# A change to a kernel

A Trainium2 kernel in raw Bass. Each change is traced through the code before it is run; then its result is given, and at the end why.

## The inputs

From the reference program:

~~~python
kernel_name = 'mk_gnn_resnorm_d4_gnn_r64_ef5f40'
~~~

The reference program's inputs, by name, type and shape:

~~~text
x: float32 [50000, 256]
src: int32 [12500]
dst: int32 [12500]
edge_attr_8: float32 [12500, 8]
edge_weight: float32 [12500]
L0_gnn_eps: float32 [1]
L0_gnn_W1: float32 [256, 256]
L0_gnn_b1: float32 [256]
L0_gnn_g1: float32 [256]
L0_gnn_be1: float32 [256]
L0_gnn_W2: float32 [256, 256]
L0_gnn_b2: float32 [256]
L0_gnn_g2: float32 [256]
L0_gnn_be2: float32 [256]
L1_gnn_W: float32 [4, 256, 64]
L1_gnn_a: float32 [4, 1, 128]
L2_gnn_Wq: float32 [256, 256]
L2_gnn_Wk: float32 [256, 256]
L2_gnn_Wv: float32 [256, 256]
L2_gnn_Wo: float32 [256, 256]
L3_gnn_W: float32 [256, 256]
L3_gnn_att_src: float32 [4, 64]
L3_gnn_att_dst: float32 [4, 64]
L3_gnn_bias: float32 [256]
~~~

## The kernel

This version passes the check below. Parts that the changes do not touch are left out, as marked.

~~~python
from contextlib import ExitStack
import concourse.bass as bass
import concourse.mybir as mybir
import numpy as np
F32 = mybir.dt.float32
I32 = mybir.dt.int32
BF16 = mybir.dt.bfloat16
F32R = mybir.dt.float32r
ALU = mybir.AluOpType
ACT = mybir.ActivationFunctionType
X = mybir.AxisListType.X
N, F, E = 50000, 256, 12500
P = 125
T = E // P
CH = 4 * P
NCH = N // CH
# ... lines 17 to 19 left out
H1, C1 = 4, 64
# ... lines 21 to 24 left out
FA = F + 8
# ... lines 26 to 30 left out
    def value(self, scale, offset=0):
# ... lines 32 to 43 left out
    def __init__(self, eng, sem, base=0):
        self.eng, self.sem, self.base, self.n = eng, sem, base, 0
# ... lines 46 to 64 left out
        uses = {}
# ... lines 66 to 79 left out
class Phase:
# ... lines 81 to 84 left out
    def sb(self, name, shape, dt=F32):
        return self.ctx.enter_context(self.nc.sbuf_tensor(f"{self.name}_{name}", shape, dt))
    def ps(self, name, shape, dt=F32):
        return self.ctx.enter_context(self.nc.psum_tensor(f"{self.name}_{name}", shape, dt))
    def sem(self, name):
        s = self.nc.alloc_semaphore(f"{self.name}_{name}")
        self.sems.append(s)
        return s
# ... lines 93 to 110 left out
    ph = Phase(nc, "setup")
    s_dma, s_g, s_g2, s_v = ph.sem("dma"), ph.sem("masks"), ph.sem("iota"), ph.sem("steps")
    s_w = ph.sem("wrow")
# ... lines 114 to 190 left out
                ch.step(dve.tensor_scalar(part[:, :], part[:, :], env["ident"][0:3, n:n + 1], None, ALU.mult))
# ... lines 192 to 199 left out
def histogram(nc, env):
    ph = Phase(nc, "hist")
    hot = ph.sb("hot", [P, 2, 2, 2, 256], BF16)
    count = ph.sb("count", [128, 2, 2, 256])
    incl = ph.sb("incl", [128, 2, 2, 256])
    tot = ph.sb("tot", [128, 4])
# ... lines 206 to 208 left out
    acc = ph.ps("acc", [128, 2, 512])
    off = ph.ps("off", [128, 512])
    s_hot, s_used = ph.pair("hot"), ph.pair("used")
    s_v, s_all, s_tot, s_off, s_one = ph.sem("steps"), ph.sem("counted"), ph.sem("totals"), ph.sem("offsets"), ph.sem("ones")
# ... lines 213 to 215 left out
    with nc.Block() as block:
# ... lines 217 to 252 left out
        def _(pe):
# ... lines 254 to 265 left out
            mm = pe.matmul(acc[:, 1, :], env["ident_bf"][:, :], env["zrow"][:, :], start=False, stop=True,
                           skip_group_check=True)
# ... lines 268 to 278 left out
def rank(nc, env, d):
    ph = Phase(nc, "rank")
# ... lines 281 to 296 left out
    rows = ph.ps("rows", [128, 4, 128])
# ... lines 298 to 302 left out
        ph.sem(n) for n in ("hot", "keyb", "table", "hotT", "counted", "transposed", "looked", "same_before", "found",
                            "place", "xc", "gram", "seed", "ones"))
    x_v = d["x"].rearrange("(c p j) f -> c p j f", p=P, j=4)
    h_v = env["H"].rearrange("(c p j) f -> c p j f", p=P, j=4)
    with nc.Block() as block:
# ... lines 308 to 323 left out
        def _(act):
# ... lines 325 to 343 left out
            def scale(at):
# ... lines 345 to 353 left out
        def _(dve):
# ... lines 355 to 383 left out
            def places(at):
# ... lines 385 to 387 left out
                wait(dve, s_scat[s], at.uses(RING, 16))
                wait(dve, s_scat2[s], at.uses(RING, 16))
# ... lines 390 to 400 left out
        def _(pe):
# ... lines 402 to 448 left out
            pe.matmul(gram[:, 1, 0:128], upper[:, :], env["ident"][:, :], start=False, stop=True, skip_group_check=True).then_inc(s_lower, 1)
            pe.wait_ge(s_lower, 1)
        @block.gpsimd
        def _(pool):
            rows_of_edges = Rows(ph, pool, E)
            def put(at):
# ... lines 455 to 457 left out
                    rows_of_edges.scatter(env["sorted"][key], place[:, s, key:key + 1], recs[:, s, :], done[s])
            run_unrolled(pool, [(0, put)], T)
            for s in range(RING):
                pool.wait_ge(s_scat[s], 16 * (T // RING))
                pool.wait_ge(s_scat2[s], 16 * (T // RING))
    ph.end()
# ... lines 464 to 470 stand in the diff
    first = ph.sb("first", [P, 2, 128])
    rows = ph.ps("rows", [128, 2, 128])
    s_dma, s_v, s_m, s_t, s_n = ph.sem("loads"), ph.sem("steps"), ph.sem("minus"), ph.sem("rows"), ph.sem("first")
    with nc.Block() as block:
        @block.sync
        def _(sp):
            sp.wait_ge(s_m, 1)
            for key in range(2):
                sp.dma_start(env["srec"][key][:, :, :], env["sorted"][key].rearrange("(p t) r -> p t r", p=P)).then_inc(s_dma, 16)
                sp.dma_start(nxt[0:P - 1, key, :], env["sorted"][key].rearrange("(p t) r -> p t r", p=P)[1:P, 0, 0:2]).then_inc(s_dma, 16)
        @block.vector
        def _(dve):
            ch = Chain(dve, s_v)
# ... lines 484 to 490 stand in the diff
                ch.step(dve.tensor_scalar(lead[:, 0:T], k, k[:, 0:1], None, ALU.is_equal))
                ch.step(dve.memset(lead[:, T:T + 1], 0.0))
                ch.step(dve.tensor_tensor(meta["lead_end"][:, :], lead[:, 0:T], lead[:, 1:T + 1], ALU.subtract))
                ch.step(dve.tensor_tensor(ends[:, 0:T - 1], k[:, 0:T - 1], k[:, 1:T], ALU.not_equal))
                ch.step(dve.tensor_tensor(ends[:, T - 1:T], k[:, T - 1:T], nxt[:, key, key:key + 1], ALU.not_equal))
                ch.step(dve.tensor_tensor(tmp[:, 0:T], ends[:, :], lead[:, 0:T], ALU.mult))
                ch.step(dve.tensor_tensor(emit[:, 0:T], ends[:, :], tmp[:, 0:T], ALU.subtract))
                ch.step(dve.tensor_scalar(emit[:, T:T + 1], ends[:, T - 1:T], 1.0, None, ALU.subtract))
                ch.step(dve.tensor_tensor(emit[:, T:T + 1], emit[:, T:T + 1], lead[:, T - 1:T], ALU.mult))
                ch.step(dve.tensor_scalar(emit[:, T:T + 1], emit[:, T:T + 1], 1.0, None, ALU.add))
                ch.step(dve.tensor_copy(meta["emit"][:, :], emit[:, :]))
# ... lines 502 to 504 left out
                ch.step(dve.tensor_scalar(tmp[:, :], emit[:, :], -float(DROP), float(DROP), ALU.mult, ALU.add))
# ... lines 506 to 508 left out
                dve.tensor_copy(first[:, key, :], k[:, 0:1].broadcast_to([P, 128])).then_inc(s_n, 1)
# ... lines 510 to 512 left out
                ch.step(dve.scalar_tensor_tensor(out=env["meta"][key]["carry"][:, :], in0=rows[0:P, key, 0:P], scalar=k[:, T - 1:T],
                                                 in1=env["after"][0:P, 0:P], op0=ALU.is_equal, op1=ALU.mult))
# ... lines 515 to 521 left out
def gin_edges(nc, env, d):
    ph = Phase(nc, "gin")
    meta, rec, gram, carry = env["meta"][0], env["srec"][0], env["gram"], env["meta"][0]["carry"]
    xd, xs = ph.sb("xd", [P, RING, F]), ph.sb("xs", [P, RING, F])
    msg, hs = ph.sb("msg", [P, RING, F]), ph.sb("hs", [P, RING, F])
    acc, lead = ph.sb("acc", [P, RING, F]), ph.sb("lead", [P, F])
    am, both, hrow = ph.sb("am", [P, RING, F]), ph.sb("both", [P, RING, F + 4]), ph.sb("hrow", [P, RING, F])
    cps = ph.ps("carried", [P, 512])
    s_d, s_s, s_sc = ([ph.sem(f"{n}{k}") for k in range(RING)] for n in ("dst_rows", "src_rows", "stored"))
    (s_msg, s_hs, s_acc, s_lead, s_am, s_row, s_both, s_gr, s_init, s_c) = (
        ph.sem(n) for n in ("message", "scaled", "summed", "lead_summed", "emitted", "rows_ready", "both", "gram",
                            "init", "carried"))
    with nc.Block() as block:
# ... lines 535 to 552 left out
        def _(act):
            def message(at):
# ... lines 555 to 557 left out
                act.wait_ge(s_d[s], at.uses(RING, 16, 16))
                wait(act, s_acc, at.count(1, 1 - RING))
                act.activation(msg[:, s, :], xd[:, s, :], ACT.Copy, scale=rec[:, at.col, 2]).then_inc(s_msg, 1)
            def scaled(at):
                s = at.slot(RING)
                act.wait_ge(s_s[s], at.uses(RING, 16, 16))
                wait(act, s_both, at.count(1, 1 - RING))
                act.activation(hs[:, s, :], xs[:, s, :], ACT.Copy, scale=env["onep"][0:P, :]).then_inc(s_hs, 1)
            run_stages(act, [(1, message), (1, scaled)], T + 1)
        @block.vector
        def _(dve):
            dve.memset(acc[:, RING - 1, :], 0.0).then_inc(s_init, 1)
            dve.memset(lead[:, :], 0.0).then_inc(s_init, 1)
            dve.memset(both[:, :, F:F + 4], 1.0).then_inc(s_init, 1)
            dve.wait_ge(s_init, 3)
            def add(at):
                s = at.slot(RING)
                wait(dve, s_am, at.count(1, 1 - RING))
                wait(dve, s_row, at.count(1, 1 - RING))
                if at.is_lead:
                    dve.wait_ge(s_lead, T)
                    dve.wait_ge(s_c, 1)
                    dve.tensor_tensor(acc[:, s, :], cps[:, 0:F], lead[:, :], ALU.add).then_inc(s_acc, 1)
                    return
                dve.wait_ge(s_msg, at.count(1, 1))
                wait(dve, s_acc, at.count(1))
                wait(dve, s_lead, at.count(1, 1 - RING))
                dve.scalar_tensor_tensor(out=acc[:, s, :], in0=acc[:, (s - 1) % RING, :], scalar=meta["same"][:, at.col],
                                         in1=msg[:, s, :], op0=ALU.mult, op1=ALU.add).then_inc(s_acc, 1)
            def keep_lead(at):
# ... lines 588 to 592 left out
                dve.scalar_tensor_tensor(out=lead[:, :], in0=acc[:, s, :], scalar=meta["lead_end"][:, at.col],
                                         in1=lead[:, :], op0=ALU.mult, op1=ALU.add).then_inc(s_lead, 1)
# ... lines 595 to 598 left out
                dve.tensor_scalar(am[:, s, :], acc[:, s, :], meta["emit"][:, at.col], None, ALU.mult).then_inc(s_am, 1)
            def rows(at):
# ... lines 601 to 606 left out
            def sums(at):
# ... lines 608 to 613 left out
        def _(pe):
            def carry_over(at):
                if at.is_lead:
                    pe.wait_ge(s_acc, T)
                    pe.matmul(cps[:, 0:F], carry[:, :], acc[:, (T - 1) % RING, :], start=True, stop=True).then_inc(s_c, 1)
# ... lines 619 to 630 left out
    ch.step(act.activation(out, tmp, ACT.Exp, scale=-0.5))
def moments(nc, env):
    ph = Phase(nc, "mom")
# ... lines 634 to 637 left out
    s_v, s_z, s_q, s_a, s_w = ph.sem("steps"), ph.sem("z"), ph.sem("sums"), ph.sem("rsqrt"), ph.sem("var")
# ... lines 639 to 686 left out
class At:
    def __init__(self, turn, unroll, a):
        self.turn, self.unroll, self.a = turn, unroll, a
    def count(self, per=1, plus=0):
        if isinstance(self.turn, int):
            return per * (self.turn * self.unroll + self.a) + plus
        return self.turn * (per * self.unroll) + (per * self.a + plus)
    def slot(self, ring):
        return self.a % ring
    def uses(self, ring, per=1, plus=0):
        if isinstance(self.turn, int):
            return per * ((self.turn * self.unroll + self.a) // ring) + plus
        return self.turn * (per * self.unroll // ring) + (per * (self.a // ring) + plus)
# ... lines 700 to 703 left out
    def is_lead(self):
        return isinstance(self.turn, int) and self.turn * self.unroll + self.a == T
def wait(eng, sem, value):
    if not (isinstance(value, int) and value <= 0):
        eng.wait_ge(sem, value)
RING = 4
def run_stages(eng, steps, total, tiles=100, unroll=RING, behind=4):
    most = max(lag for lag, _ in steps)
    head = unroll * -(-(most + behind) // unroll)
    for t in range(head):
        for lag, step in steps:
            if 0 <= t - lag < total:
                step(At(0, unroll, t - lag))
    with eng.Fori(head // unroll, tiles // unroll) as turn:
        for a in range(unroll):
            for lag, step in steps:
                step(At(turn, unroll, a - lag))
    for t in range(unroll * (tiles // unroll), total + most):
        for lag, step in steps:
            if 0 <= t - lag < total:
                step(At(0, unroll, t - lag))
def run_unrolled(eng, steps, total, ring=RING):
    most = max(lag for lag, _ in steps)
    for t in range(total + most):
        for lag, step in steps:
            if 0 <= t - lag < total:
                step(At(0, ring, t - lag))
# ... lines 731 to 739 left out
def row_moments(dve, rows, s_rows, st, s_st, mv, s_mv, q, neg, s_q, s_used, s_hold, counted=2):
    def stats(at):
        s = at.slot(RING)
        dve.wait_ge(s_rows, at.count(1, 1))
        wait(dve, s_mv, at.count(1, 1 - RING))
        dve.bn_stats(st[:, s, :], rows[:, s, :]).then_inc(s_st, 1)
    def aggregate(at):
        s = at.slot(RING)
        wait(dve, s_q, at.count(counted, counted - counted * RING))
        dve.wait_ge(s_st, at.count(1, 1))
        dve.sem_inc(s_hold, 1)
        dve.bn_aggr(mv[:, s, :], st[:, s, :]).then_inc(s_mv, 1)
    def last(at):
        s = at.slot(RING)
        dve.wait_ge(s_mv, at.count(1, 1))
        wait(dve, s_used, at.count(1, 1 - RING))
        dve.tensor_scalar(q[:, s, :], mv[:, s, 1:2], EPS, None, ALU.add).then_inc(s_q, 1)
        dve.tensor_scalar(neg[:, s, :], mv[:, s, 0:1], -1.0, None, ALU.mult).then_inc(s_q, 1)
    return stats, aggregate, last
def normalise(act, sem, at, s_q, q, lnq, r, neg, nm, rows, out, s_stored, s_out, kept=RING, landed=16):
    s, o = at.slot(RING), at.slot(kept)
    act.wait_ge(s_q, at.count(2, 2))
    ch = Chain(act, sem, at.count(3))
    rsqrt(act, ch, r[:, s, :], lnq[:, s, :], q[:, s, :])
    ch.step(act.activation(nm[:, s, :], neg[:, s, :], ACT.Copy, scale=r[:, s, :]))
    wait(act, s_stored[o], at.uses(kept, landed))
    act.activation(out[:, o, :], rows[:, s, :], ACT.Identity, bias=nm[:, s, :], scale=r[:, s, :]).then_inc(s_out, 1)
def mlp(nc, env):
    ph = Phase(nc, "mlp")
# ... lines 769 to 774 left out
    stats = ph.sb("stats", [128, KH, NCH, 6])
    mv = ph.sb("mv", [128, KH, 2])
# ... lines 777 to 779 left out
    s_t, s_hT, s_1, s_r, s_2, s_y, s_st = (ph.sem(n) for n in ("transposed", "hT", "y1", "r", "y2", "y2_copied", "stats"))
    s_v, s_a, s_w = ph.sem("steps"), ph.sem("rsqrt"), ph.sem("var")
# ... lines 782 to 896 left out
def nodes(nc, env, d):
    ph = Phase(nc, "nodes")
    J, HC, LONG = 2, CH // 2, 2 * RING
# ... lines 900 to 903 left out
    x3T, ex = ph.sb("x3T", [128, RING, KH, HC]), ph.sb("exp", [P, RING, J, F])
    el, v, out = ph.sb("elu", [P, RING, J, F]), ph.sb("v", [P, RING, J, F]), ph.sb("out", [P, RING, J, F])
    st, mv = ph.sb("stats", [P, RING, J, 6]), ph.sb("mv", [P, RING, J, 2])
    q, lnq, r, nm = (ph.sb(n, [P, RING, 3, J]) for n in ("q", "lnq", "r", "nm"))
# ... lines 908 to 911 left out
    (s_z, s_zp, s_u, s_q, s_r, s_nm, s_x1, s_x2, s_x3, s_t3, s_c3, s_xp, s_ex, s_el, s_v, s_q2, s_r2, s_out) = (
        ph.sem(n) for n in ("z", "zp", "u", "q", "r", "nm", "x1", "x2", "x3", "x3T", "x3T_copied", "xp", "exp", "elu", "v", "q2", "r2", "out"))
    s_st1, s_st2, s_mv1, s_mv2, c_ra, c_rb, s_hold, s_hold_p = (
        ph.sem(n) for n in ("stats1", "stats2", "mv1", "mv2", "rsqrt_a", "rsqrt_b", "hold", "hold_pool"))
# ... lines 916 to 1021 left out
            def add(at):
                s, c, b = at.slot(RING), at.slot(RING) // 2, at.slot(2)
                dve.wait_ge(s_zp, at.count(1, 1))
                dve.wait_ge(s_x[c], at.uses(RING, 32, 32))
                wait(dve, s_x1, at.count(J, J - J * RING))
                wait(dve, s_x2, at.count(J, J - J * RING))
                wait(dve, s_x3, at.count(J, J - J * RING))
                dve.tensor_tensor(u[:, s, :, :], zp[:, b, :, :], x[:, s, :, :], ALU.add).then_inc(s_u, 1)
# ... lines 1030 to 1093 left out
            def add(at):
                s = at.slot(RING)
                pool.wait_ge(s_el, at.count(1, 1))
                pool.wait_ge(s_x3, at.count(J, J))
                wait(pool, s_out, at.count(J, J - J * RING))
                pool.tensor_tensor(v[:, s, :, :], el[:, s, :, :], x3[:, at.slot(LONG), :, :], ALU.add).then_inc(s_v, 1)
            run_stages(pool, [(10, add), (5, first_two)], tiles, tiles, LONG, LONG)
    ph.end()
def gat_edges(nc, env, d):
    ph = Phase(nc, "gat")
    meta, carry = env["meta"][0], env["meta"][0]["carry"]
    w, ws, w_self = env["w_gat"], env["w_gat_s"], env["w_self"]
    HW = F + 2 * H1
    LONG = 2 * RING
    xd, xs = ph.sb("xd", [P, RING, F]), ph.sb("xs", [P, LONG, F])
    xT = ph.sb("xT", [128, RING, 4, P])
    low, hg, msg = ph.sb("low", [P, RING, HW]), ph.sb("hg", [P, RING, HW]), ph.sb("msg", [P, RING, F + H1])
    sc = ph.sb("scores", [P, RING, 4, H1])
    acc, lead = ph.sb("acc", [P, RING, F + H1]), ph.sb("lead", [P, F + H1])
    den, rr = ph.sb("den", [P, RING, H1]), ph.sb("rr", [P, RING, H1])
# ... lines 1114 to 1116 left out
    st, mv, q, lnq, r, nm = (ph.sb(n, [P, RING, k]) for n, k in (("st", 6), ("mv", 2), ("q", 2), ("lnq", 2), ("r", 2), ("nm", 2)))
    x3T = ph.sb("x3T", [128, RING, KH, P])
    xa = ph.sb("xa", [P, RING, FA])
    ex, el, v, out = (ph.sb(n, [P, RING, F]) for n in ("ex", "el", "v", "out"))
    neg, neg3 = ph.sb("neg", [P, RING, 1]), ph.sb("neg3", [P, RING, 1])
    st3, mv3, q3, lnq3, r3, nm3 = (ph.sb(n, [P, RING, k]) for n, k in (("st3", 6), ("mv3", 2), ("q3", 1), ("lnq3", 1), ("r3", 1), ("nm3", 1)))
    tp, hp = ph.ps("tp", [128, 2, 4, 128]), ph.ps("hp", [P, 2, 512])
    tp3, xp, cps = ph.ps("tp3", [128, 4, 128]), ph.ps("xp", [P, 2, 512]), ph.ps("cps", [P, 512])
# ... lines 1125 to 1131 left out
     s_hold) = (ph.sem(n) for n in names)
    stages, AHEAD = dict(unroll=LONG, behind=LONG), 3
    with nc.Block() as block:
# ... lines 1135 to 1167 left out
        def _(pe):
            def carry_over(at):
                if at.is_lead:
                    pe.wait_ge(s_acc, T)
                    pe.matmul(cps[:, 0:F + H1], carry[:, :], acc[:, (T - 1) % RING, :], start=True, stop=True).then_inc(s_c, 1)
# ... lines 1173 to 1184 left out
            def project(at):
# ... lines 1186 to 1192 left out
                for k in range(KH):
                    mm = pe.matmul(hp[:, b, F + H1:HW], xT[:, s, 2 + k, :], ws[:, k, :], start=(k == 0), stop=(k == 1),
                                   skip_group_check=True)
# ... lines 1196 to 1264 left out
        def _(dve):
# ... lines 1266 to 1304 left out
            def messages(at):
                s = at.slot(RING)
                dve.wait_ge(s_e, at.count(1, 1))
                dve.tensor_tensor(msg[:, s, 0:F].rearrange("p (h c) -> p h c", h=H1), hg[:, s, 0:F].rearrange("p (h c) -> p h c", h=H1),
                                  msg[:, s, F:F + H1].unsqueeze(2).broadcast_to([P, H1, C1]), ALU.mult).then_inc(s_m, 1)
            def add(at):
                s = at.slot(RING)
                wait(dve, s_hn, at.count(1, 1 - RING))
                wait(dve, s_den, at.count(1, 1 - RING))
                if at.is_lead:
                    dve.wait_ge(s_lead, T)
                    dve.wait_ge(s_c, 1)
                    dve.tensor_tensor(acc[:, s, :], cps[:, 0:F + H1], lead[:, :], ALU.add).then_inc(s_acc, 1)
                    return
                dve.wait_ge(s_m, at.count(1, 1))
                wait(dve, s_acc, at.count(1))
                wait(dve, s_lead, at.count(1, 1 - RING))
                dve.scalar_tensor_tensor(out=acc[:, s, :], in0=acc[:, (s - 1) % RING, :], scalar=meta["same"][:, at.col],
                                         in1=msg[:, s, :], op0=ALU.mult, op1=ALU.add).then_inc(s_acc, 1)
            @edges_only
            def keep_lead(at):
# ... lines 1326 to 1328 left out
                dve.scalar_tensor_tensor(out=lead[:, :], in0=acc[:, s, :], scalar=meta["lead_end"][:, at.col],
                                         in1=lead[:, :], op0=ALU.mult, op1=ALU.add).then_inc(s_lead, 1)
            def denominators(at):
# ... lines 1332 to 1335 left out
            def reciprocals(at):
# ... lines 1337 to 1340 left out
            def quotients(at):
# ... lines 1342 to 1352 left out
            def elus(at):
# ... lines 1354 to 1358 left out
            def residual(at):
                s, l = at.slot(RING), at.slot(LONG)
                dve.wait_ge(s_elu, at.count(1, 1))
                dve.wait_ge(s_s[l], at.uses(LONG, 16, 16))
                wait(dve, s_x3, at.count(1, 1 - RING))
                dve.scalar_tensor_tensor(out=u[:, s, :], in0=elu[:, s, :], scalar=-1.0, in1=xs[:, l, :],
                                         op0=ALU.add, op1=ALU.add).then_inc(s_u, 1)
            stats, aggregate, _ = row_moments(dve, u, s_u, st, s_st, mv, s_mv, q, neg, s_q, s_x3, s_hold, 3)
            def variances(at):
# ... lines 1368 to 1370 left out
                dve.tensor_scalar(q[:, s, 0:1], mv[:, s, 1:2], EPS, None, ALU.add).then_inc(s_q, 1)
                dve.tensor_scalar(q[:, s, 1:2], mv[:, s, 1:2], 1.0 + EPS, EPS * EPS, ALU.mult, ALU.add).then_inc(s_q, 1)
                dve.tensor_scalar(neg[:, s, :], mv[:, s, 0:1], -1.0, None, ALU.mult).then_inc(s_q, 1)
            def keep_xp(at):
                s, b = at.slot(RING), at.slot(2)
                dve.wait_ge(s_xp, at.count(1, 1))
                wait(dve, s_el, at.count(1, 1 - RING))
                wait(dve, s_w3[s], at.uses(RING, 16))
                dve.tensor_copy(xa[:, s, :], xp[:, b, 0:FA]).then_inc(s_xa, 1)
            def elus3(at):
                s = at.slot(RING)
                dve.wait_ge(s_ex, at.count(1, 1))
                wait(dve, s_v, at.count(1, 1 - RING))
                dve.scalar_tensor_tensor(out=el[:, s, :], in0=ex[:, s, :], scalar=1.0, in1=xa[:, s, 0:F],
                                         op0=ALU.min, op1=ALU.max).then_inc(s_el, 1)
            def residual3(at):
                s, l = at.slot(RING), at.slot(LONG)
                dve.wait_ge(s_el, at.count(1, 1))
                wait(dve, s_out, at.count(1, 1 - RING))
                dve.tensor_tensor(v[:, s, :], el[:, s, :], x3[:, l, :], ALU.add).then_inc(s_v, 1)
# ... lines 1391 to 1396 left out
def segment_max(nc, env, name, value, most, heads):
    ph = Phase(nc, name)
    meta, key = env["meta"][1], env["srec"][1][:, :, 1]
# ... lines 1400 to 1405 left out
    both, full = ph.sb("both", [P, 2, 2 * heads]), ph.sb("full", [P, 2, heads])
    rows = ph.ps("rows", [P, 2 * heads + 4, 128])
    s_v, s_ends, s_rows = ph.sem("steps"), ph.sem("ends"), ph.sem("rows")
    with nc.Block() as block:
# ... lines 1410 to 1417 left out
            ch.step(dve.tensor_scalar(cut[:, :], meta["same"][:, :], low, -low, ALU.mult, ALU.add))
# ... lines 1419 to 1439 left out
        def _(pe):
            pe.wait_ge(s_ends, 1)
            for n in range(2 * heads + 2):
                mm = pe.transpose(rows[:, n, 0:P], ends[:, n, 0:P], env["ident"][0:P, 0:P])
            mm.then_inc(s_rows, 1)
    ph.end()
class Sums:
    def __init__(self, ph, dve, meta, V, weights, acc, msg, lead, carried, heads):
        self.dve, self.meta, self.V, self.weights, self.heads = dve, meta, V, weights, heads
        self.acc, self.msg, self.lead, self.carried = acc, msg, lead, carried
        self.summed, self.sem_msg, self.sem_lead, self.sem_carry = (ph.sem(n) for n in ("summed", "messages", "lead_summed", "carried"))
    def messages(self, at):
        if at.is_lead:
# ... lines 1453 to 1462 stand in the diff
                          self.V[:, at.col, :].rearrange("p o (h c) -> p (o h) c", h=H),
                          a.unsqueeze(2).broadcast_to([P, H, F // H]), ALU.mult).then_inc(self.sem_msg, 1)
    def add(self, at):
        dve, s = self.dve, at.slot(RING)
        if at.is_lead:
            dve.wait_ge(self.sem_lead, T)
# ... lines 1469 to 1481 stand in the diff
        dve, s = self.dve, at.slot(RING)
        dve.wait_ge(self.summed, at.count(1, 1))
        wait(dve, self.sem_lead, at.count(1))
        dve.scalar_tensor_tensor(out=self.lead[:, :], in0=self.acc[:, s, :], scalar=self.meta["lead_end"][:, at.col],
                                 in1=self.lead[:, :], op0=ALU.mult, op1=ALU.add).then_inc(self.sem_lead, 1)
    def carry_over(self, pe, carry):
        pe.wait_ge(self.summed, T)
        pe.matmul(self.carried, carry[:, :], self.acc[:, (T - 1) % RING, :], start=True, stop=True).then_inc(self.sem_carry, 1)
def attention_scores(nc, env, V, score):
    ph = Phase(nc, "att1")
    meta, rec = env["meta"][1], env["srec"][1]
    xd, xs = ph.sb("xd", [P, RING, F]), ph.sb("xs", [P, RING, F])
# ... lines 1494 to 1496 left out
    tp, kq, vp = ph.ps("tp", [128, 2, 4, 128]), ph.ps("kq", [P, 2, 512]), ph.ps("vp", [P, 2, 512])
    s_d, s_s, s_o = ([ph.sem(f"{n}{k}") for k in range(RING)] for n in ("dst_rows", "src_rows", "kept"))
    s_t, s_xT, s_rest, s_p, s_qs, s_V, s_dot, c1, s_wr, s_wp = (
        ph.sem(n) for n in ("transposed", "xT", "xT_rest", "projected", "q", "v", "scored", "steps", "w_rounded", "w_parts"))
    pairs = ((0, 0), (0, 1), (1, 0))
    with nc.Block() as block:
        @block.gpsimd
        def _(pool):
            dram = Rows(ph, pool, N)
            def fetch(at):
                s = at.slot(RING)
                wait(pool, s_t, at.count(1, 1 - RING))
                wait(pool, s_o[s], at.uses(RING, 32))
# ... lines 1510 to 1513 left out
        def _(sp):
            def keep(at):
                s = at.slot(RING)
                sp.wait_ge(s_d[s], at.uses(RING, 16, 16))
                for a, n in CUTS:
                    sp.dma_start(env["D2"][at.col, a:a + n, :].rearrange("o p f -> (o p) f"), xd[a:a + n, s, :]).then_inc(s_o[s], 16)
# ... lines 1520 to 1523 left out
        def _(pe):
            pe.wait_ge(s_wp, 2)
            def turn_rows(at):
                s, b = at.slot(RING), at.slot(2)
                pe.wait_ge(s_d[s], at.uses(RING, 16, 16))
                pe.wait_ge(s_s[s], at.uses(RING, 16, 16))
# ... lines 1530 to 1547 left out
        def _(act):
# ... lines 1549 to 1553 left out
            def copy_out(at):
# ... lines 1555 to 1558 left out
                act.copy(V[:, at.col, :].rearrange("p o f -> p (o f)"), vp[:, b, 0:F]).then_inc(s_V, 1)
# ... lines 1560 to 1583 left out
def attention_sums(nc, env, d, V, score, most, ends):
    ph = Phase(nc, "att2")
    meta, carry, w_o, w_self = env["meta"][1], env["meta"][1]["carry"], env["w_o"], env["w_self"]
    W, LONG = F + H2, 2 * RING
    xd, msg, acc, lead = ph.sb("xd", [P, LONG, F]), ph.sb("msg", [P, RING, W]), ph.sb("acc", [P, RING, W]), ph.sb("lead", [P, W])
    den, rr = ph.sb("den", [P, RING, H2]), ph.sb("rr", [P, RING, H2])
    on, onT = ph.sb("on", [P, RING, F]), ph.sb("onT", [128, RING, KH, P])
    u, x3, x3T = ph.sb("u", [P, RING, F]), ph.sb("x3_xp", [P, LONG, F + FA]), ph.sb("x3T", [128, RING, KH, P])
    st, mv, neg, q, lnq, r, nm = (ph.sb(n, [P, RING, k]) for n, k in (("st", 6), ("mv", 2), ("neg", 1), ("q", 1), ("lnq", 1), ("r", 1), ("nm", 1)))
    tp, op, cps = ph.ps("tp", [128, 2, 4, 128]), ph.ps("op", [P, 2, 512]), ph.ps("cps", [P, 512])
    tp3, xp = ph.ps("tp3", [128, 4, 128]), ph.ps("xp", [P, 2, 512])
    fin = ph.sb("fin", [P, RING, F])
    s_l = [ph.sem(f"kept_rows{k}") for k in range(LONG)]
    s_f, s_wf = ([ph.sem(f"{n}{k}") for k in range(RING)] for n in ("final_loaded", "final_stored"))
    s_w, s_k = ([ph.sem(f"{n}{k}") for k in range(LONG)] for n in ("xp_stored", "x3_kept"))
    s_t3, s_x3T, s_xp, s_xa, s_ends = (ph.sem(n) for n in ("x3_transposed", "x3T", "xp", "xa", "ends"))
    (s_a, s_den, s_rr, s_on, s_t, s_onT, s_o, s_u, s_st, s_mv, s_q, s_x3, s_init, s_hold, c0, ca) = (
        ph.sem(n) for n in ("weights", "den", "rr", "normed", "transposed", "copied", "product", "u", "stats", "mv", "q", "x3",
                            "init", "hold", "steps0", "rsqrt"))
    sums = Sums(ph, nc.vector, meta, V, score, acc, msg, lead, cps[:, 0:W], H2)
    with nc.Block() as block:
# ... lines 1605 to 1624 left out
        def _(pool):
            dram = Rows(ph, pool, N)
            def put(at):
# ... lines 1628 to 1640 left out
        def _(pe):
# ... lines 1642 to 1670 left out
            def carry_over(at):
                if at.is_lead:
                    sums.carry_over(pe, carry)
            run_stages(pe, [(0, carry_over), (7, product_x3), (5, turn_x3), (2, product), (1, turn)], T + 1, unroll=LONG, behind=LONG)
        @block.scalar
        def _(act):
# ... lines 1677 to 1683 left out
            def norm(at):
# ... lines 1685 to 1699 left out
        def _(dve):
# ... lines 1701 to 1707 left out
            def add(at):
                wait(dve, s_on, at.count(1, 1 - RING))
                wait(dve, s_den, at.count(1, 1 - RING))
                sums.add(at)
            def denominators(at):
                s = at.slot(RING)
                dve.wait_ge(sums.summed, at.count(1, 1))
                wait(dve, s_rr, at.count(1, 1 - RING))
                dve.tensor_scalar(den[:, s, :], acc[:, s, F:W], TINY, None, ALU.max).then_inc(s_den, 1)
            def reciprocals(at):
# ... lines 1718 to 1720 left out
                dve.reciprocal(rr[:, s, :], den[:, s, :]).then_inc(s_rr, 1)
            def quotients(at):
# ... lines 1723 to 1725 left out
                dve.tensor_tensor(on[:, s, :].rearrange("p (h c) -> p h c", h=H2),
                                  acc[:, s, 0:F].rearrange("p (h c) -> p h c", h=H2),
                                  rr[:, s, :].unsqueeze(2).broadcast_to([P, H2, C2]), ALU.mult).then_inc(s_on, 1)
            def residual(at):
                s, b = at.slot(RING), at.slot(2)
                dve.wait_ge(s_o, at.count(1, 1))
                dve.wait_ge(s_l[at.slot(LONG)], at.uses(LONG, 32, 32))
                wait(dve, s_x3, at.count(1, 1 - RING))
                dve.tensor_tensor(u[:, s, :], op[:, b, 0:F], xd[:, at.slot(LONG), :], ALU.add).then_inc(s_u, 1)
            stats, aggregate, last = row_moments(dve, u, s_u, st, s_st, mv, s_mv, q, neg, s_q, s_x3, s_hold)
# ... lines 1736 to 1738 left out
def attention(nc, env, d, ends):
    with ExitStack() as ctx:
        V = ctx.enter_context(nc.sbuf_tensor("att_v", [P, T, F], F32))
        score = ctx.enter_context(nc.sbuf_tensor("att_score", [P, T, H2], F32))
# ... lines 1743 to 1746 left out
def self_scores(nc, env, V, ends, edge, loop, top):
    ph = Phase(nc, "self1")
    meta, carry = env["meta"][1], env["meta"][1]["carry"]
    last, mine, both = ph.sb("last", [P, 8]), ph.sb("mine", [P, T, 8]), ph.sb("both", [P, T, 8])
    nxt, carryT = ph.sb("next", [P, T]), ph.sb("carryT", [P, P])
    tp, tail = ph.ps("tp", [P, 512]), ph.ps("tail", [P, 512])
    s_rows, s_v, s_last, s_t, s_copy, s_tail = (ph.sem(n) for n in ("src_rows", "steps", "last", "turned", "copied", "tail"))
    with nc.Block() as block:
# ... lines 1755 to 1762 left out
        def _(pe):
            pe.transpose(tp[:, 0:P], carry[:, :], env["ident"][0:P, 0:P]).then_inc(s_t, 1)
            pe.wait_ge(s_copy, 1)
            pe.wait_ge(s_last, 1)
            pe.matmul(tail[:, 0:8], carryT[:, :], last[:, :], start=True, stop=True).then_inc(s_tail, 1)
        @block.vector
        def _(dve):
# ... lines 1770 to 1772 left out
            dve.tensor_scalar(last[:, :], ends[:, T, :], meta["emit"][:, T:T + 1], None, ALU.mult).then_inc(s_last, 1)
            ch.go(dve.memset(nxt[:, T - 1:T], 0.0))
            ch.go(dve.tensor_copy(nxt[:, 0:T - 1], meta["same"][:, 1:T]))
            ch.step(dve.tensor_tensor(mine[:, :, :], ends[:, 0:T, :], meta["emit"][:, 0:T].unsqueeze(2).broadcast_to([P, T, 8]), ALU.mult))
            dve.wait_ge(s_last, 1)
            ch.step(dve.tensor_tensor(both[:, :, :], last[:, :].unsqueeze(1).broadcast_to([P, T, 8]),
                                      meta["lead_end"][:, :].unsqueeze(2).broadcast_to([P, T, 8]), ALU.mult))
# ... lines 1780 to 1785 left out
            ch.step(dve.tensor_tensor(top[:, :, :], both[:, :, 0:H1], both[:, :, H1:8], ALU.add))
            ch.step(dve.scalar_tensor_tensor(out=loop[:, :, :], in0=top[:, :, :], scalar=ALPHA, in1=top[:, :, :], op0=ALU.mult, op1=ALU.max))
            dve.wait_ge(s_rows, 16 * T)
            ch.step(dve.tensor_tensor(top[:, :, :], both[:, :, H1:8], V[:, :, F:F + H1], ALU.add))
            ch.step(dve.scalar_tensor_tensor(out=edge[:, :, :], in0=top[:, :, :], scalar=ALPHA, in1=top[:, :, :], op0=ALU.mult, op1=ALU.max))
            ch.step(dve.tensor_tensor(top[:, :, :], edge[:, :, :], loop[:, :, :], ALU.max))
    ph.end()
def self_sums(nc, env, d, V, edge, loop, most):
    ph = Phase(nc, "self2")
# ... lines 1795 to 1810 stand in the diff
        return ap.unsqueeze(2).broadcast_to([P, H1, C1])
    def mine(at):
        return loop[:, 0, :] if at.is_lead else loop[:, at.col, :].rearrange("p o h -> p (o h)")
    with nc.Block() as block:
        @block.sync
        def _(sp):
            def load(at):
                s = at.slot(LONG)
                wait(sp, s_v, at.count(1, 1 - LONG))
                src = env["D3"][at.col, :, :].rearrange("o p f -> (o p) f")
                load_rows(sp, xd[:, s, :], src, s_l[s])
            run_stages(sp, [(0, load)], T + 1, unroll=LONG, behind=LONG)
        @block.gpsimd
        def _(pool):
            dram = Rows(ph, pool, N)
            pool.wait_ge(s_a, 3)
# ... lines 1827 to 1866 stand in the diff
            ch.step(dve.tensor_scalar(most[:, :, :], most[:, :, :], -BIG, BIG, ALU.max, ALU.min))
            ch.step(dve.tensor_tensor(most[:, :, :], most[:, :, :], finite[:, :, :], ALU.mult))
            ch.go(dve.tensor_tensor(edge[:, :, :], edge[:, :, :], most[:, :, :], ALU.subtract))
# ... lines 1870 to 1883 stand in the diff
            def reciprocals(at):
                s = at.slot(RING)
# ... lines 1886 to 1908 stand in the diff
        V = ctx.enter_context(nc.sbuf_tensor("self_v", [P, T, FA], F32))
        edge, loop, top, most = (ctx.enter_context(nc.sbuf_tensor(f"self_{n}", [P, T, H1], F32)) for n in ("edge", "loop", "top", "most"))
        self_scores(nc, env, V, ends, edge, loop, top)
        segment_max(nc, env, "selfm", top, most, H1)
        self_sums(nc, env, d, V, edge, loop, most)
def graph_net(nc, d):
    with ExitStack() as ctx:
        def sb(name, shape, dt=F32):
            return ctx.enter_context(nc.sbuf_tensor(name, shape, dt))
        def scratch(name, shape):
            return nc.dram_tensor(name, shape, F32, kind="Internal").ap()
        env = {
            "ident": sb("ident", [128, 128]), "ident_bf": sb("ident_bf", [128, 128], BF16),
            "before": sb("before", [128, 128]), "after": sb("after", [128, 128]), "ones": sb("ones", [128, 128]),
            "iota_row": sb("iota_row", [128, 256], BF16),
            "zrow": sb("zrow", [128, 512], BF16), "zcol": sb("zcol", [128, 128]), "zwide": sb("zwide", [128, F + 4]),
            "onep": sb("onep", [128, 1]), "minus1": sb("minus1", [128, 1]),
# ... lines 1926 to 1929 left out
            "w_self": sb("w_self", [128, KH, F + 8]), "w_kv": sb("w_kv", [128, KH, 2 * F]),
            "w_q": sb("w_q", [128, KH, F]), "w_o": sb("w_o", [128, KH, F]),
            "XP": scratch("XP", [N, FA]), "X1": scratch("X1", [N, F]), "X2": scratch("X2", [N, F]),
            "Y2": scratch("Y2", [NCH, 128, KH * CH]), "D2": scratch("D2", [T, P, F]), "G3": scratch("G3", [T + 1, P, F]), "D3": scratch("D3", [T + 1, P, F + FA]),
            "sorted": [scratch("by_src", [E, RC]), scratch("by_dst", [E, RC])],
        }
# ... lines 1936 to 1942 stand in the diff
        env["meta"] = meta
        env["srec"] = [sb(f"srec{k}", [P, T, RC]) for k in range(2)]
        with ExitStack() as early:
            env["gram"] = early.enter_context(nc.psum_tensor("gram", [128, KH, 512], F32))
            with ExitStack() as sort:
                env["rec"] = sort.enter_context(nc.sbuf_tensor("rec", [P, T, RC], F32))
# ... lines 1949 to 1960 left out
        ends = ctx.enter_context(nc.sbuf_tensor("ends", [P, T + 1, 8], F32))
# ... lines 1962 to 1985 left out
~~~

## The check

Each version is built for the chip and then run in the instruction-level simulator with its race detector on. The run must end, and the outputs must be finite and agree with the reference within bounds. A version can fail by a data race, a semaphore race, a deadlock, NaN or inf, wrong values, a read of memory that it has not written, or a refusal by the build. The simulator fills memory that was never written with NaN and refuses most reads of bytes that still belong to an earlier tile.

## Change 1, to the kernel above

~~~diff
--- before.py
+++ after.py
@@ -464,7 +464,6 @@
 def segments(nc, env):
     ph = Phase(nc, "seg")
     nxt = ph.sb("next", [P, 2, 2])
-    lead = ph.sb("lead", [P, T + 1])
     ends = ph.sb("ends", [P, T])
     emit = ph.sb("emit", [P, T + 1])
     tmp = ph.sb("tmp", [P, T + 1])
@@ -484,7 +483,7 @@
             dve.memset(nxt[:, :, :], -1.0).then_inc(s_m, 1)
             dve.wait_ge(s_dma, 64)
             for key in range(2):
-                r, meta = env["srec"][key], env["meta"][key]
+                r, meta, lead = env["srec"][key], env["meta"][key], env["meta"][key]["lead"]
                 k = r[:, :, key]
                 ch.step(dve.memset(meta["same"][:, 0:1], 0.0))
                 ch.step(dve.tensor_tensor(meta["same"][:, 1:T], k[:, 1:T], k[:, 0:T - 1], ALU.is_equal))
@@ -1453,10 +1452,6 @@
             return
         dve, s, H = self.dve, at.slot(RING), self.heads
         a = self.weights[:, at.col, :].rearrange("p o h -> p (o h)")
-        if self.msg is None:
-            rows = self.V[:, at.col, 0:F].rearrange("p o (h c) -> p (o h) c", h=H)
-            dve.tensor_tensor(rows, rows, a.unsqueeze(2).broadcast_to([P, H, F // H]), ALU.mult).then_inc(self.sem_msg, 1)
-            return
         wait(dve, self.summed, at.count(1, 1 - RING))
         dve.tensor_copy(self.msg[:, s, F:F + H], a).then_inc(self.sem_msg, 1)
         dve.tensor_tensor(self.msg[:, s, 0:F].rearrange("p (h c) -> p h c", h=H),
@@ -1469,13 +1464,11 @@
             dve.wait_ge(self.sem_carry, 1)
             dve.tensor_tensor(self.acc[:, s, :], self.carried, self.lead[:, :], ALU.add).then_inc(self.summed, 1)
             return
-        in_place = self.msg is None
-        dve.wait_ge(self.sem_msg, at.count(1, 1) if in_place else at.count(2, 2))
+        dve.wait_ge(self.sem_msg, at.count(2, 2))
         wait(dve, self.summed, at.count(1))
         wait(dve, self.sem_lead, at.count(1, 1 - RING))
-        rows = self.V[:, at.col, 0:F + self.heads].rearrange("p o f -> p (o f)") if in_place else self.msg[:, s, :]
         dve.scalar_tensor_tensor(out=self.acc[:, s, :], in0=self.acc[:, (s - 1) % RING, :], scalar=self.meta["same"][:, at.col],
-                                 in1=rows, op0=ALU.mult, op1=ALU.add).then_inc(self.summed, 1)
+                                 in1=self.msg[:, s, :], op0=ALU.mult, op1=ALU.add).then_inc(self.summed, 1)
     def keep_lead(self, at):
         if at.is_lead:
             return
@@ -1795,16 +1788,17 @@
     meta, carry = env["meta"][1], env["meta"][1]["carry"]
     W, LONG = F + H1, 2 * RING
     finite = ph.sb("finite", [P, T, H1])
-    xd, acc, lead = ph.sb("xd", [P, LONG, F + FA]), ph.sb("acc", [P, RING, W]), ph.sb("lead", [P, W])
+    xd, acc, pick = ph.sb("xd", [P, LONG, F + FA]), ph.sb("acc", [P, RING, W]), ph.sb("pick", [P, RING, P])
     den, rr = ph.sb("den", [P, RING, H1]), ph.sb("rr", [P, RING, H1])
-    t1, ex, v, out = (ph.sb(n, [P, RING, F]) for n in ("t1", "ex", "v", "out"))
+    t1, quo, ex, out = (ph.sb(n, [P, RING, F]) for n in ("t1", "quo", "ex", "out"))
+    ident = env["ident"][0:P, 0:P]
     st, mv, neg, q, lnq, r, nm = (ph.sb(n, [P, RING, k]) for n, k in (("st", 6), ("mv", 2), ("neg", 1), ("q", 1), ("lnq", 1), ("r", 1), ("nm", 1)))
-    cps = ph.ps("cps", [P, 512])
+    cps, tot, v = ph.ps("cps", [P, 512]), ph.ps("tot", [P, RING, F]), ph.ps("v", [P, RING, F])
     s_l, s_w = [ph.sem(f"kept_rows{k}") for k in range(LONG)], [ph.sem(f"stored{k}") for k in range(RING)]
     (s_a, s_own, s_den, s_rr, s_tot, s_quot, s_ex, s_el, s_v, s_st, s_mv, s_q, s_out, s_init, s_hold, c0, ca) = (
         ph.sem(n) for n in ("weights", "own", "den", "rr", "totals", "quotients", "exp", "elu", "v", "stats", "mv", "q", "out",
                             "init", "hold", "steps0", "rsqrt"))
-    sums = Sums(ph, nc.vector, meta, V, V[:, :, F:W], acc, None, lead, cps[:, 0:W], H1)
+    s_m, s_sum, s_pick, s_lead, s_c = (ph.sem(n) for n in ("messages", "summed", "picked", "lead_summed", "carried"))
     def heads(ap):
         return ap.rearrange("p (h c) -> p h c", h=H1)
     def each_head(ap):
@@ -1827,40 +1821,65 @@
             def own(at):
                 s, l = at.slot(RING), at.slot(LONG)
                 pool.wait_ge(s_l[l], at.uses(LONG, 32, 32))
-                wait(pool, s_el, at.count(1, 1 - RING))
+                wait(pool, s_tot, at.count(1, 1 - RING))
                 pool.tensor_tensor(heads(t1[:, s, :]), heads(xd[:, l, F:2 * F]), each_head(mine(at)), ALU.mult).then_inc(s_own, 1)
-            def add(at):
-                s, l = at.slot(RING), at.slot(LONG)
-                pool.wait_ge(s_el, at.count(1, 1))
-                wait(pool, s_out, at.count(1, 1 - RING))
-                pool.tensor_tensor(v[:, s, :], ex[:, s, :], xd[:, l, 0:F], ALU.add).then_inc(s_v, 1)
             def put(at):
                 s = at.slot(RING)
                 pool.wait_ge(s_out, at.count(1, 1))
                 dram.scatter(d["out"], meta["write"][:, at.col], out[:, s, :], s_w[s])
-            run_unrolled(pool, [(0, own), (6, put), (3, add)], T + 1)
+            run_unrolled(pool, [(0, own), (7, put)], T + 1)
             for s in range(RING):
                 pool.wait_ge(s_w[s], 16 * (T // RING + (s == 0)))
         @block.tensor
         def _(pe):
-            sums.carry_over(pe, carry)
+            pe.matmul(cps[:, 0:W], env["zcol"][:, 0:P], env["zwide"][:, 0:W], start=True, stop=True)
+            def leads(at):
+                if at.is_lead:
+                    pe.wait_ge(s_sum, T)
+                    pe.matmul(cps[:, 0:W], carry[:, :], acc[:, (T - 1) % RING, :], start=False, stop=True, skip_group_check=True).then_inc(s_c, 1)
+                    return
+                s = at.slot(RING)
+                pe.wait_ge(s_pick, at.count(1, 1))
+                pe.wait_ge(s_m, at.count(1, 1))
+                pe.matmul(cps[:, 0:W], pick[:, s, :], V[:, at.col, 0:W].rearrange("p o f -> p (o f)"),
+                          start=False, stop=True, skip_group_check=True).then_inc(s_lead, 1)
+            def totals(at):
+                s = at.slot(RING)
+                wait(pe, s_quot, at.count(1, 1 - RING))
+                pe.wait_ge(s_own, at.count(1, 1))
+                pe.matmul(tot[:, s, :], ident, t1[:, s, :], start=True, stop=False)
+                pe.wait_ge(s_sum, at.count(1, 1))
+                pe.matmul(tot[:, s, :], ident, acc[:, s, 0:F], start=False, stop=True).then_inc(s_tot, 1)
+            def residual(at):
+                s, l = at.slot(RING), at.slot(LONG)
+                wait(pe, s_out, at.count(1, 1 - RING))
+                pe.wait_ge(s_l[l], at.uses(LONG, 32, 32))
+                pe.matmul(v[:, s, :], ident, xd[:, l, 0:F], start=True, stop=False)
+                pe.wait_ge(s_el, at.count(1, 1))
+                pe.matmul(v[:, s, :], ident, ex[:, s, :], start=False, stop=True).then_inc(s_v, 1)
+            run_stages(pe, [(0, leads), (0, totals), (4, residual)], T + 1, unroll=LONG, behind=LONG)
         @block.scalar
         def _(act):
             act.wait_ge(s_a, 1)
             act.activation(V[:, :, F:W], edge[:, :, :], ACT.Exp).then_inc(s_a, 1)
             act.activation(loop[:, :, :], loop[:, :, :], ACT.Exp).then_inc(s_a, 1)
+            def picks(at):
+                if at.is_lead:
+                    return
+                s = at.slot(RING)
+                wait(act, s_lead, at.count(1, 1 - RING))
+                act.activation(pick[:, s, :], ident, ACT.Copy, scale=meta["lead"][:, at.col]).then_inc(s_pick, 1)
             def exps(at):
                 s = at.slot(RING)
                 act.wait_ge(s_quot, at.count(1, 1))
                 wait(act, s_v, at.count(1, 1 - RING))
-                act.activation(ex[:, s, :], t1[:, s, :], ACT.Exp, bias=env["minus1"][0:P, :]).then_inc(s_ex, 1)
+                act.activation(ex[:, s, :], quo[:, s, :], ACT.Exp, bias=env["minus1"][0:P, :]).then_inc(s_ex, 1)
             def norm(at):
                 normalise(act, ca, at, s_q, q, lnq, r, neg, nm, v, out, s_w, s_out)
-            run_stages(act, [(3, norm), (0, exps)], T + 1)
+            run_stages(act, [(0, picks), (6, norm), (3, exps)], T + 1)
         @block.vector
         def _(dve):
             dve.memset(acc[:, RING - 1, :], 0.0).then_inc(s_init, 1)
-            dve.memset(lead[:, :], 0.0).then_inc(s_init, 1)
             ch = Chain(dve, c0)
             ch.step(dve.tensor_tensor(finite[:, :, :], most[:, :, :], most[:, :, :], ALU.subtract))
             ch.step(dve.tensor_scalar(finite[:, :, :], finite[:, :, :], 0.0, None, ALU.is_equal))
@@ -1870,14 +1889,27 @@
             ch.step(dve.tensor_tensor(loop[:, :, :], loop[:, :, :], most[:, :, :], ALU.subtract))
             dve.sem_inc(s_a, 1)
             dve.wait_ge(s_a, 3)
-            dve.wait_ge(s_init, 2)
+            dve.wait_ge(s_init, 1)
+            def messages(at):
+                if at.is_lead:
+                    return
+                rows = V[:, at.col, 0:F].rearrange("p o (h c) -> p (o h) c", h=H1)
+                dve.tensor_tensor(rows, rows, each_head(V[:, at.col, F:W].rearrange("p o h -> p (o h)")), ALU.mult).then_inc(s_m, 1)
             def add(at):
+                s = at.slot(RING)
                 wait(dve, s_tot, at.count(1, 1 - RING))
                 wait(dve, s_den, at.count(1, 1 - RING))
-                sums.add(at)
+                if at.is_lead:
+                    dve.wait_ge(s_c, 1)
+                    dve.tensor_copy(acc[:, s, :], cps[:, 0:W]).then_inc(s_sum, 1)
+                    return
+                dve.wait_ge(s_m, at.count(1, 1))
+                wait(dve, s_sum, at.count(1))
+                dve.scalar_tensor_tensor(out=acc[:, s, :], in0=acc[:, (s - 1) % RING, :], scalar=meta["same"][:, at.col],
+                                         in1=V[:, at.col, 0:W].rearrange("p o f -> p (o f)"), op0=ALU.mult, op1=ALU.add).then_inc(s_sum, 1)
             def denominators(at):
                 s = at.slot(RING)
-                dve.wait_ge(sums.summed, at.count(1, 1))
+                dve.wait_ge(s_sum, at.count(1, 1))
                 wait(dve, s_rr, at.count(1, 1 - RING))
                 dve.scalar_tensor_tensor(out=den[:, s, :], in0=acc[:, s, F:W], scalar=TINY, in1=mine(at),
                                          op0=ALU.max, op1=ALU.add).then_inc(s_den, 1)
@@ -1886,23 +1918,19 @@
                 dve.wait_ge(s_den, at.count(1, 1))
                 wait(dve, s_quot, at.count(1, 1 - RING))
                 dve.reciprocal(rr[:, s, :], den[:, s, :]).then_inc(s_rr, 1)
-            def totals(at):
-                s = at.slot(RING)
-                dve.wait_ge(s_own, at.count(1, 1))
-                dve.tensor_tensor(t1[:, s, :], t1[:, s, :], acc[:, s, 0:F], ALU.add).then_inc(s_tot, 1)
             def quotients(at):
                 s = at.slot(RING)
                 dve.wait_ge(s_tot, at.count(1, 1))
                 dve.wait_ge(s_rr, at.count(1, 1))
-                dve.tensor_tensor(heads(t1[:, s, :]), heads(t1[:, s, :]), each_head(rr[:, s, :]), ALU.mult).then_inc(s_quot, 1)
+                wait(dve, s_el, at.count(1, 1 - RING))
+                dve.tensor_tensor(heads(quo[:, s, :]), heads(tot[:, s, :]), each_head(rr[:, s, :]), ALU.mult).then_inc(s_quot, 1)
             def elus(at):
                 s = at.slot(RING)
                 dve.wait_ge(s_ex, at.count(1, 1))
-                dve.scalar_tensor_tensor(out=ex[:, s, :], in0=ex[:, s, :], scalar=1.0, in1=t1[:, s, :], op0=ALU.min, op1=ALU.max).then_inc(s_el, 1)
+                dve.scalar_tensor_tensor(out=ex[:, s, :], in0=ex[:, s, :], scalar=1.0, in1=quo[:, s, :], op0=ALU.min, op1=ALU.max).then_inc(s_el, 1)
             stats, aggregate, last = row_moments(dve, v, s_v, st, s_st, mv, s_mv, q, neg, s_q, s_out, s_hold)
-            run_stages(dve, [(0, sums.messages), (3, elus), (0, add), (4, stats), (0, sums.keep_lead), (0, denominators),
-                             (4, aggregate), (1, totals), (0, reciprocals), (4, last), (1, quotients)],
-                       T + 1)
+            run_stages(dve, [(0, messages), (4, elus), (0, add), (5, stats), (0, denominators), (5, aggregate), (2, quotients),
+                             (0, reciprocals), (5, last)], T + 1)
     ph.end()
 def self_loops(nc, env, d, ends):
     with ExitStack() as ctx:
@@ -1936,7 +1964,7 @@
         flat = env["XP"].rearrange("n f -> (n f)")
         env["H"] = flat[0:N * F].rearrange("(n f) -> n f", f=F)
         meta = [{
-            "same": sb(f"same{k}", [P, T]), "lead_end": sb(f"lead_end{k}", [P, T]), "emit": sb(f"emit{k}", [P, T + 1]),
+            "same": sb(f"same{k}", [P, T]), "lead": sb(f"lead{k}", [P, T + 1]), "lead_end": sb(f"lead_end{k}", [P, T]), "emit": sb(f"emit{k}", [P, T + 1]),
             "node": sb(f"node{k}", [P, T + 1], I32), "other": sb(f"other{k}", [P, T], I32),
             "write": sb(f"write{k}", [P, T + 1], I32), "carry": sb(f"carry{k}", [P, P]),
         } for k in range(2)]
~~~

### Trace

1. Hunks in order.
- `segments`: the local `lead` is dropped; `lead` becomes `env["meta"][key]["lead"]`, `[P, T+1]`.
- `Sums.messages` and `Sums.add`: the in-place branches are removed.
- `self_sums` buffers: SBUF `pick [125,4,125]` and `quo` are new. `tot` and `v` are PSUM `[125,4,256]` fp32. New semaphores are `s_m, s_sum, s_pick, s_lead, s_c`.
- Pool: `own` waits on `s_tot`, `add` is removed, `put` lags 7.
- PE: a zeroing matmul into `cps`, then `leads`, `totals`, `residual`.
- ACT: new `picks`, `exps` reads `quo`, lags 0/6/3.
- DVE: the `lead` memset is dropped and `s_init` awaits 1. `messages` and `add` are local, `totals` is removed, `quotients` reads `tot`.
- `meta` gains `lead{k}`.

2. `meta["lead"]`. `segments` writes columns `0:T` with `is_equal` and column `T` with `memset`, per key, in an earlier phase. `picks` reads columns 0 to 99. The bytes are written under that name before the first read.

3. `Sums`. The printed remaining user is `attention_sums`, which passes a real `msg`. Its wait `at.count(2, 2)` equals the former non-in-place count, so its behaviour is unchanged.

4. Space and operands. `cps` is 2048 bytes per partition. `tot` and `v` are 4·256·4 = 4096 bytes each. The total is 10240 of 16384 bytes, five banks.
- SBUF: `pick` adds 2000 bytes, `quo` replaces `v`, the local `lead` (1040 bytes) goes, and `meta` adds 808. Growth is small.
- Zero matmul: `zcol[:, 0:125]` and `zwide[:, 0:260]`, with `zwide` of width F+4 = 260 = W. The output `[125,260]` fits one bank.
- `quotients` has one PSUM input, and `bn_stats` and the ACT `Identity` have one each. Pool no longer touches `v`.
- The writer of `zcol` and `zwide` is in lines left out.

5. `cps` accumulation. The zero matmul has `start=True`. Tiles 0 to 99 add `pick.T @ V`, a diagonal of 0/1 times the rows, and the lead turn adds the carry with `start=False`. No other matmul starts in that bank. The Trainium skill, "PSUM — Partial Sum Buffer", states that matmuls start and complete in program order. So `s_c >= 1` covers all 101 earlier writes before `tensor_copy(acc[:, s, :], cps[:, 0:W])`. The sum of the messages of the first run equals the running sum at `lead_end`, and this place closes on value too.

6. SBUF rings.
- `pick` slot reuse waits `s_lead >= i-3`, which is tile i-4's read.
- `t1`: `own(i)` waits `s_tot >= i-3`. That is the second matmul of `totals(i-4)`, which follows the one reading `t1`.
- `acc`: `add(i)` waits `s_tot >= i-3` and `s_den >= i-3`. The carry read of slot 99 % 4 = 3 has no later writer, since tile 100 writes slot 0.
- `quo`: `quotients(i)` waits `s_el >= i-3`, and `elus(i-4)` followed `s_ex >= i-3`.
- `ex`: `exps(i)` waits `s_v >= i-3`.
- `xd`: the load waits `s_v >= i-7`. `residual(i-8)` follows `totals(i-8)` on PE, which waited for `s_own`.

Each is ordered by a printed wait.

7. Waits by turn: is there a cycle?
- PE turn t needs `picks(t)`, `messages(t)`, `quotients(t-4)`, `own(t)`, `add(t)`, `norm(t-8)` and `elus(t-4)`.
- `quotients(t-4)` is DVE turn t-2, `elus(t-4)` is second in DVE turn t, and `norm(t-8)` is ACT turn t-2.
- DVE turn t needs `exps(t-4)` (ACT turn t-1), `residual(t-5)` (PE turn t-1), `totals(t-2)` and `norm(t-9)`.
- ACT turn t needs `last(t-6)` (DVE turn t-1), `quotients(t-3)` (DVE turn t-1) and `residual(t-7)`.
- Pool turn t: `put(t-7)` needs `norm(t-7)`, ACT turn t-1. `norm(t-6)` needs store t-10, Pool turn t-3.
- Lead turn: PE waits `s_sum >= 100`, met in DVE turn 99. DVE `add(100)` then waits `s_c`, and `totals(100)` waits `s_sum >= 101`.
- Loop bounds: the PE head is 16 and the loop runs to t = 95. DVE and ACT heads are 12 and their loops run to t = 99. Tile 100 is unrolled in each case.

No cycle appears.

8. Banks of `tot`. Each slot is 1024 bytes, so with a bank-aligned start slots 0 and 1 share one bank and slots 2 and 3 the next. Any start leaves pairs of slots in a bank or a slot across two. All 125 partitions are used, so every quadrant is touched.

Does a start clear an open group? Each slot's two matmuls are adjacent on PE, with no other start in that bank between them, so the written bits are right.

Is the DVE read kept apart from PE writes to the neighbouring slot? `quotients(0)` reads `tot[:, 0, :]` after `s_tot >= 1` and `s_rr >= 1`. `totals(1)` writes `tot[:, 1, :]`. Its wait `wait(pe, s_quot, at.count(1, 1 - RING))` has value 1-3 = -2 and is skipped. Its other waits are `s_own >= 2` and `s_sum >= 2`. DVE issues `add(1)` in turn 1 and `quotients(0)` in turn 2.

Before `quotients(0)`, DVE waits only on `s_m`, `s_sum`, `s_den`, `s_rr`, `s_tot >= 1` and `s_a`. `add(2)` waits `s_tot >= -1`, also skipped. Nothing makes `quotients(0)` follow `totals(1)`, which would need `s_tot >= 2`, and nothing makes `totals(1)` follow `quotients(0)`.

The same page states that a TensorE write and a VectorE read on one bank and quadrant collide even at disjoint columns, and that guarding goes by bank. This is an unordered pair in one bank, at the first tiles.

9. Middle and last trips of `tot`. `totals(53)` writes slot 1 after `s_quot >= 50`, which is `quotients(49)`. `quotients(52)` reads slot 0 after `s_tot >= 53`. The latest earlier DVE wait on that semaphore, in `add(54)`, is `s_tot >= 51`, and `stats(49)` waits on `residual(49)`, in PE turn 53 after `totals(53)`.

That corrects the expectation from step 8. From DVE turn 5, `stats(t-5)` waits `s_v >= t-4`, which is `residual(t-5)` in PE turn t-1, after `totals(t-1)`. So `quotients(t-2)` follows `totals(t-1)` from turn 5 on. For even i, `totals(i+1)` is then ordered before `quotients(i)`. For odd i, the partner write `totals(i+3)` waits `s_quot >= i`, only tile i-1. But it also waits `s_sum >= i+4`, and `add(i+3)` is issued after `quotients(i)` on DVE. The steady state is mostly closed; turns 2 to 4 are not. `quotients(0)` against `totals(1)` and `quotients(2)` against `totals(3)` stay open.

10. Banks of `v`. `residual(1)` writes slot 1 in PE turn 5 after `s_el >= 2`, from `elus(1)`, second in DVE turn 5. `stats(0)` reads slot 0 later in DVE turn 5 after `s_v >= 1` only. Neither waits for the other, and the two run at nearly the same time. This repeats for every even tile: `stats(52)` waits `s_v >= 53` while `residual(53)` waits `s_out >= 50` and `s_el >= 54`. ACT `norm(i)` also reads the bank, against `stats(i+1)`. This is a second, recurring conflict.

11. Weighing. The printed lines show no refusal, no unwritten read and no cycle, and the values match. The bank conflicts lack an ordering on every schedule: `tot` at tiles 0 and 1 comes first, then `v` on every even tile. The version is expected to fail as a data race through a PSUM bank conflict.

Verdict before the run: it fails with a data race (chance of passing: 6 in 100).

### Result

The version failed with a data race.

~~~text
PsumBankConflict: PSUM bank conflict (core 0): DVE READ(self2_tot) and the earlier PE WRITE(self2_tot) both use PSUM bank 1, partitions 0-31, and nothing orders them: the earlier instruction is PE instruction #13684 and engine DVE is only synchronized with PE instructions through #13681.
Prior Instruction I-21384 :  PE Matmult wait:S[self2_summed]>=2 out=[dt.float32@self2_tot_set+256:[[1024, 125], [1, 256]]] in=[dt.float32@self2_acc_set+260:[[1040, 125], [1, 256]], dt.float32@ident_set:[[128, 125], [1, 125]]] start_tensor_calc=False stop_tensor_calc=True tile_size=(128, 128) tile_position=(0, 0)  update:S[self2_totals]++1
Current Instruction I-22184 : DVE TensorTensor wait:S[self2_rr]>=1 out=[dt.float32@self2_quo_set:[[1024, 125], [1, 256]]] in=[dt.float32@self2_tot_set:[[1024, 125], [1, 256]], dt.float32@self2_rr_set:[[16, 125], [1, 4], [0, 64]]] op=AluOpType.mult  update:S[self2_quotients]++1
~~~

## Trying a fix

Step 8 found it. I-21384 is the second matmul of `totals(1)` at `self2_tot_set+256`; I-22184 is `quotients(0)`, with DVE synchronized only through #13681 of #13684. A repair gives live tiles separate banks; two whole-bank slots suffice for `tot`, four for step 10's conflict on `v`.

~~~diff
--- before.py
+++ after.py
@@ -1794,5 +1794,5 @@
     ident = env["ident"][0:P, 0:P]
     st, mv, neg, q, lnq, r, nm = (ph.sb(n, [P, RING, k]) for n, k in (("st", 6), ("mv", 2), ("neg", 1), ("q", 1), ("lnq", 1), ("r", 1), ("nm", 1)))
-    cps, tot, v = ph.ps("cps", [P, 512]), ph.ps("tot", [P, RING, F]), ph.ps("v", [P, RING, F])
+    cps, tot, v = ph.ps("cps", [P, 512]), ph.ps("tot", [P, 2, 512]), ph.ps("v", [P, RING, 512])[:, :, 0:F]
     s_l, s_w = [ph.sem(f"kept_rows{k}") for k in range(LONG)], [ph.sem(f"stored{k}") for k in range(RING)]
     (s_a, s_own, s_den, s_rr, s_tot, s_quot, s_ex, s_el, s_v, s_st, s_mv, s_q, s_out, s_init, s_hold, c0, ca) = (
@@ -1846,9 +1846,9 @@
             def totals(at):
                 s = at.slot(RING)
-                wait(pe, s_quot, at.count(1, 1 - RING))
+                wait(pe, s_quot, at.count(1, -1))
                 pe.wait_ge(s_own, at.count(1, 1))
-                pe.matmul(tot[:, s, :], ident, t1[:, s, :], start=True, stop=False)
+                pe.matmul(tot[:, at.slot(2), 0:F], ident, t1[:, s, :], start=True, stop=False)
                 pe.wait_ge(s_sum, at.count(1, 1))
-                pe.matmul(tot[:, s, :], ident, acc[:, s, 0:F], start=False, stop=True).then_inc(s_tot, 1)
+                pe.matmul(tot[:, at.slot(2), 0:F], ident, acc[:, s, 0:F], start=False, stop=True).then_inc(s_tot, 1)
             def residual(at):
                 s, l = at.slot(RING), at.slot(LONG)
@@ -1924,5 +1924,5 @@
                 dve.wait_ge(s_rr, at.count(1, 1))
                 wait(dve, s_el, at.count(1, 1 - RING))
-                dve.tensor_tensor(heads(quo[:, s, :]), heads(tot[:, s, :]), each_head(rr[:, s, :]), ALU.mult).then_inc(s_quot, 1)
+                dve.tensor_tensor(heads(quo[:, s, :]), heads(tot[:, at.slot(2), 0:F]), each_head(rr[:, s, :]), ALU.mult).then_inc(s_quot, 1)
             def elus(at):
                 s = at.slot(RING)
~~~

Each slot of `tot` and `v` fills one bank. `totals(i)` waits for `quotients(i-2)`, in DVE turn i, whose needs come from PE turn i-1 or earlier, apart from `messages` and `add`, so no cycle appears. `residual(i)` already waits for `norm(i-4)`, which follows `stats(i-4)`. PSUM takes seven banks, 14336 of 16384 bytes; `tot` at bank 1 suggests only `cps` lies below. A hidden fault or a refused view of `v` remains the risk. Chance of passing: 85 in 100.

The patched version passed the check.

The pass confirms that whole-bank slots and `wait(pe, s_quot, at.count(1, -1))` order this version; it was not run on a chip. The patch cures the fault. It gives up slots: `totals(i)` now waits for `quotients(i-2)` instead of `quotients(i-4)`, and PSUM grows from five banks to seven. The hunk for `v` was not run alone, so its need rests on step 10. The sentence of the try that sets `messages` and `add` apart is too wide: in DVE turn i only the lead turn's `add(100)` needs PE turn i, through `s_c`, and `leads(100)` comes before `totals(100)` on PE, so no cycle follows.

## Why change 1 failed

The rule comes from the Trainium skill, "PSUM — Partial Sum Buffer": two engines on one bank and quadrant collide even at disjoint columns. Where such accesses overlap on a chip, it reports `PSUM_COLLISION` and reads can return wrong data. Before the change the total stayed in SBUF `t1` and `v` was an SBUF tensor, so neither had a bank to share.

The trace in hindsight. Step 8 decided it.

Step 8, "DVE waits only on `s_m`, `s_sum`, `s_den`, `s_rr`, `s_tot >= 1` and `s_a`": it also waits `s_init >= 1` and, through the `ch` steps, presumably `c0`, both of which DVE itself increments.

Step 9, "it also waits `s_sum >= i+4`": only the second matmul of `totals(i+3)` follows that wait. The first follows `leads(i+3)` and its `s_m >= i+4`, except for `totals(100)`, since `leads(100)` waits only `s_sum >= 100`.

Step 10, "`residual(1)` writes slot 1 in PE turn 5 after `s_el >= 2`": only its second matmul follows that wait. The first, which also writes slot 1, follows `totals(5)` and its `s_sum >= 6`. The pair with `stats(0)` is unordered either way.

Step 9, "turns 2 to 4 are not": turn 3 is as closed as the later odd tiles. `quotients(1)` follows `totals(0)` through `s_tot >= 2`, and `totals(4)` comes after `leads(4)`, which waits `s_m >= 5`, and `messages(4)` is issued after `quotients(1)`.

Step 10, "This repeats for every even tile", and step 11 with it: tile 100 is an exception, since there is no tile 101 to write the slot beside it.

Step 4 left the writer of `zcol` and `zwide` to left-out lines, and step 3 rested on the printed users of `Sums`. The patched version keeps both, which settles them for the simulator. No run tested the `v` conflicts of step 10 or the steady state of step 9 alone.

To carry over. When a ring of slots moves into PSUM, divide the 2 KiB bank by the slot size. Where slots share a bank, check that any two accesses to them by different engines in one quadrant are ordered, a read against the matmuls into the neighbouring slot and also a ScalarE read against a VectorE read, starting with the first trips, where waits with values of zero or less are skipped.
